# A change to a kernel

A Trainium2 kernel in raw Bass. Each change is traced through the code before it is run; then its result is given, and at the end why.

## The inputs

From the reference program:

~~~python
kernel_name = 'mk_early_fusion_embed_d1_tok_img1024_r4_794f15'
~~~

The reference program's inputs, by name, type and shape:

~~~text
x: float32 [16, 3, 96, 96]
x_txt: int32 [16, 32]
L0_tok_W: float32 [256, 768]
L0_tok_b: float32 [256]
L0_txt_weight_l: float32 [32000, 128]
L0_txt_weight_r: float32 [128, 256]
L0_attn_W_q: float32 [256, 1024]
L0_attn_W_k: float32 [256, 1024]
L0_attn_W_v: float32 [256, 1024]
L0_attn_W_gate: float32 [256, 1024]
L0_attn_b_gate: float32 [1024]
L0_attn_W_o: float32 [1024, 256]
L0_ffn_Wg: float32 [256, 8]
L0_ffn_W1: float32 [8, 256, 512]
L0_ffn_b1: float32 [8, 512]
L0_ffn_W2: float32 [8, 512, 256]
L0_ffn_b2: float32 [8, 256]
~~~

## The kernel

This version passes the check below. Parts that the changes do not touch are left out, as marked.

~~~python
from contextlib import ExitStack
import numpy as np
import concourse.bass as bass
from concourse import mybir
F32 = mybir.dt.float32
F32R = mybir.dt.float32r
I32 = mybir.dt.int32
U32 = mybir.dt.uint32
ALU = mybir.AluOpType
ACT = mybir.ActivationFunctionType
AX_X = mybir.AxisListType.X
P = 128
B, NP, NT = 16, 36, 32
T = NP + NT
TOK = B * T
D, PD = 256, 768
KE = 128
VOCAB = 32000
H, DK = 16, 64
HP = H // 2
E, FH = 8, 512
DC, PC, FC = D // P, PD // P, FH // P
HALF = TOK // 2
GB = 4
G = B // GB
GT = GB * T
HB = B // 2
U_LIMIT = 1e25
LN_EPS = 1e-5
MATS = 4
# ... lines 31 to 40 stand in the diff
        cursor = [16512]
        def sb(name, shape, dt=F32, at=None):
            c = cursor if at is None else at
            t = nc.alloc_sbuf_tensor_at(name, shape, dt, offset=c[0])
            c[0] += -(-int(np.prod(shape[1:])) * 4 // 32) * 32
            assert c[0] <= nc.sbuf_usable_end
            return t
# ... lines 48 to 55 stand in the diff
        ident = sb("ident", [P, P])
        mean_w = sb("mean_w", [P, P])
# ... lines 58 to 60 left out
        btok = sb("btok", [P, DC])
        u_ok = sb("u_ok", [P, B])
# ... lines 63 to 99 stand in the diff
        qA = [sb(f"qA{i}", [P, TOK]) for i in range(2)]
        vb = [sb(f"vb{i}", [P, B, P]) for i in range(2)]
        pb = [sb(f"pb{i}", [P, 2, GT]) for i in range(2)]
        pb_end = cursor[0]
        wraw = [sb(f"wraw{i}", [P, WA + 1]) for i in range(2)]
        bneg = [sb(f"bneg{i}", [P, 1]) for i in range(2)]
# ... lines 106 to 123 stand in the diff
        gx = sb("gx", [P, DC, TOK], at=over)
        gq, ga, gsum, gprod = (sb(n, [P, TOK], at=over) for n in ("gq", "ga", "gsum", "gprod"))
# ... lines 126 to 130 left out
        ps = ctx.enter_context(nc.psum_tensor("ps", [P, 8, 512], F32))
        def slot(k, n=GT):
            return ps[:, 2 * k:2 * k + 2, 0:n]
        def half(t, c, lead=()):
            return t[(slice(None),) + lead + (slice(c * HALF, (c + 1) * HALF),)].rearrange(
                "p (j n) -> p j n", j=2)
        def banks(t):
            return t.rearrange("p (j n) -> p j n", j=2)
# ... lines 139 to 144 left out
        s_wr, s_wo, s_wg = sem("s_wr"), sem("s_wo"), sem("s_wg")
        s_const = sem("s_const")
        s_gt_mm, s_gt = sem("s_gt_mm"), sem("s_gt")
        s_patch_mm, s_text_mm, s_emb, s_txt = sem("s_patch_mm"), sem("s_text_mm"), sem("s_emb"), sem("s_txt")
        s_mean, s_xc, s_sq, s_var, s_std = sem("s_mean"), sem("s_xc"), sem("s_sq"), sem("s_var"), sem("s_std")
        s_rstd, s_xn, s_xnhi, s_xnlo = sem("s_rstd"), sem("s_xn"), sem("s_xnhi"), sem("s_xnlo")
        s_wload = [sem("s_wload0"), sem("s_wload1")]
        s_whi, s_wlo = sem("s_whi"), sem("s_wlo")
        s_proj, s_exp, s_u, s_scan, s_ku = sem("s_proj"), sem("s_exp"), sem("s_u"), sem("s_scan"), sem("s_ku")
        s_uok, s_qraw, s_a, s_qa = sem("s_uok"), sem("s_qraw"), sem("s_a"), sem("s_qa")
# ... lines 155 to 169 stand in the diff
        block = ctx.enter_context(nc.Block())
        def early(n, count):
            return isinstance(n, int) and n < count
# ... lines 173 to 177 left out
        def _(sp):
            sp.dma_start(idx_i[:], x_idx).then_inc(s_idx_in, 16)
            for i in range(EP):
# ... lines 181 to 183 left out
                if i == 0:
                    sp.dma_start(wr[:], w_r).then_inc(s_wr, 16)
                    sp.dma_start(btok[:], b_tok).then_inc(s_wr, 16)
            sp.dma_start(pt[:, 1], patches[1]).then_inc(s_emb_in[EP], 16)
            for hp in range(HP):
                if hp >= 2:
                    sp.wait_ge(s_wlo, hp - 1)
                sp.dma_start(wraw[hp % 2][:], w_attn[hp]).then_inc(s_wload[hp % 2], 16)
# ... lines 192 to 199 stand in the diff
                with sp.Fori(0, HP) as hp:
# ... lines 201 to 222 stand in the diff
                    pe.matmul(dst, slo, mhi[n], start=(i == 0), stop=False)
                    pe.matmul(dst, shi, mlo[n], start=False, stop=False)
                    last = pe.matmul(dst, shi, mhi[n], start=False, stop=(i == len(pairs) - 1))
            return last
        @block.tensor
        def _(pe):
# ... lines 229 to 269 left out
            def project(hp, par, mat, c):
                k = key_slot(hp, c) if mat == KEY else c
                pairs = [(whi[par][:, mat, m, :], wlo[par][:, mat, m, :],
# ... lines 273 to 394 left out
            pe.wait_ge(s_way, 1)
            out_projection(0, 0)
            out_projection(0, 1)
            pe.wait_ge(s_o, 4 * HP)
            pe.wait_ge(s_p, 4 * HP)
            out_projection(1, 0, (0,))
            mean(1, 0)
# ... lines 402 to 477 stand in the diff
                act.wait_ge(s_patch_mm, c + 1)
                for m in range(DC):
# ... lines 480 to 490 left out
            def split_stream(k, c):
                act.wait_ge(s_xn, 2 * k + c + 1)
                act.activation(xnhi[:, :, c * HALF:(c + 1) * HALF], xc[:, c], ACT.Copy).then_inc(s_xnhi, 1)
# ... lines 494 to 501 left out
            def evacuate_gate(hp, par, c):
                tok = slice(c * HALF, (c + 1) * HALF)
# ... lines 504 to 565 left out
            def general():
                with act.Fori(0, HP) as hp:
                    act.wait_ge(s_gw, 16 * hp + 16)
                    act.wait_ge(s_gdone, hp + 1)
                    act.activation(bneg[0][:], wraw[0][:, WA:WA + 1], ACT.Copy, scale=-1.0).then_inc(s_gset, 1)
# ... lines 571 to 575 left out
            act.wait_ge(s_ok, 1)
# ... lines 577 to 631 stand in the diff
            def link(ins):
                links[0] += 1
                ins.then_inc(s_link, 1)
                dve.wait_ge(s_link, links[0])
# ... lines 636 to 660 left out
            def normalise(k, c):
                n = 2 * k + c
                dve.wait_ge(s_std, n + 1)
                dve.reciprocal(rstd(c), std[:, c, :]).then_inc(s_rstd, 1)
                dve.wait_ge(s_rstd, n + 1)
                dve.wait_ge(s_sq, n + 1)
                for m in range(DC):
                    last = dve.tensor_tensor(xc[:, c, m, :], xc[:, c, m, :], rstd(c), ALU.mult)
                last.then_inc(s_xn, 1)
            def split_stream(k, c):
                dve.wait_ge(s_xnhi, 2 * k + c + 1)
                tok = slice(c * HALF, (c + 1) * HALF)
                dve.tensor_tensor(xnlo[:, :, tok], xc[:, c], xnhi[:, :, tok].bitcast(F32), ALU.subtract
                                  ).then_inc(s_xnlo, 1)
            def decay(hp, par):
                for c in range(2):
# ... lines 677 to 685 left out
                    dve.tensor_tensor(half(kU[par], c), slot(key_slot(hp, c)), half(U, c), ALU.mult).then_inc(s_ku, 1)
                dve.wait_ge(s_uok, hp + 1)
                dve.scalar_tensor_tensor(u_ok[:], U[:].rearrange("p (b t) -> p b t", t=T)[:, :, T - 1], U_LIMIT,
                                         u_ok[:], ALU.is_le, ALU.mult).then_inc(s_uok, 1)
# ... lines 690 to 696 stand in the diff
                    dve.wait_ge(s_omm, 4 * a + g - 1)
                dve.tensor_tensor(pb[g % 2][0:T].bitcast(U32), ps[0:T, 4:6, 0:GT].bitcast(U32), causal_bits[0:T],
# ... lines 699 to 770 left out
            dve.drain().then_inc(s_way, 1)
            def residual(c, m):
                dve.wait_ge(s_womm, 2 * c + m + 1)
# ... lines 774 to 805 stand in the diff
            dve.wait_ge(s_exps, 1)
            link(dve.tensor_reduce(rs[:, 1, :], pr[:], AX_X, ALU.add))
# ... lines 808 to 811 left out
            link(last)
            for r in range(RT):
# ... lines 814 to 849 stand in the diff
            pool.memset(mean_w[:], 1.0 / D).then_inc(s_const, 1)
            pool.memset(eps[:], LN_EPS).then_inc(s_const, 1)
            pool.memset(ones[:], 1.0).then_inc(s_const, 1)
            pool.wait_ge(s_const, 4)
            pool.affine_select(out=ident[:], in_=ident[:], compare_op=ALU.not_equal, fill=1.0, base=0,
                               pattern=[[-1, P]], channel_multiplier=1).then_inc(s_const, 1)
            pool.wait_ge(s_idx, 1)
            for g in range(G):
# ... lines 858 to 865 stand in the diff
            pool.memset(first[:].rearrange("p (b t) -> p b t", t=T)[:, :, 0:1], 1.0)
            keep = causal[:].rearrange("p h (b t) -> p (h b) t", t=T)
            pool.affine_select(out=keep, in_=keep, compare_op=ALU.is_ge, fill=0.0, base=0,
                               pattern=[[0, 2 * GB], [1, T]], channel_multiplier=-1).then_inc(s_const, 1)
# ... lines 870 to 874 left out
            def scale_q(hp, par):
                for c in range(2):
                    pool.wait_ge(s_qraw, 2 * hp + 1 + c)
                    pool.wait_ge(s_a, 4 * hp + 2 + 2 * c)
# ... lines 879 to 885 stand in the diff
                scale_q(hp, par)
            split_pair(0, 0)
            pool.wait_ge(s_xnlo, 2)
            pool.memset(u_g[:].rearrange("p (b t) -> p b t", t=T)[:, :, 0:1], 0.0).then_inc(s_first, 1)
# ... lines 890 to 892 left out
            with pool.Fori(2, HP - 2, 2) as i:
                pair_step(i, 0)
# ... lines 895 to 928 stand in the diff
    from concourse.bass_utils import run_bass_kernel_spmd as run
# ... lines 930 to 932 left out
    def rows(w, n):
        w = a(w)
        return w.reshape(n, P, w.shape[-1]).transpose(1, 0, 2)
    mats = [a(w).reshape(DC, P, HP, P).transpose(2, 1, 0, 3).reshape(HP, P, DC * P)
            for w in (L0_attn_W_gate, L0_attn_W_k, L0_attn_W_q, L0_attn_W_v)]
    arrays = {
# ... lines 939 to 945 left out
        "w_o": c(rows(L0_attn_W_o, HP)),
# ... lines 947 to 961 stand in the diff
~~~

## The check

Each version is built for the chip and then run in the instruction-level simulator with its race detector on. The run must end, and the outputs must be finite and agree with the reference within bounds. A version can fail by a data race, a semaphore race, a deadlock, NaN or inf, wrong values, a read of memory that it has not written, or a refusal by the build. The simulator fills memory that was never written with NaN and refuses most reads of bytes that still belong to an earlier tile.

## Change 1, to the kernel above

~~~diff
--- before.py
+++ after.py
@@ -31,10 +31,17 @@
 GATE, KEY, QUERY, VALUE = range(MATS)
 WA = MATS * DC * P
 WF = DC * FH
-FPACK = 2 * WF + FC + DC
 EP = 3
 RT = -(-TOK // P)
-def build(nc, x_idx, patches, w_tok, b_tok, w_l, w_r, w_attn, w_o, w_gate, w_ffn, out, scores_dram):
+DUP = RT * P - TOK
+PICKS = 2
+A = PICKS * RT
+NB = (PICKS * TOK - E) // P + E
+BN = -(-TOK // P)
+XQ = -(-HALF // P)
+XTAIL = HALF - (XQ - 1) * P
+EARLY_W = 3
+def build(nc, x_idx, patches, w_tok, b_tok, w_l, w_r, w_attn, w_o, w_gate, w_ffn, b_ffn, out, xrows):
     with ExitStack() as ctx:
         def sem(name):
             return ctx.enter_context(nc.semaphore(name))
@@ -48,8 +55,10 @@
         hT = sb("hT", [P, DC, TOK])
         xnhi = sb("xnhi", [P, DC, TOK], F32R)
         xnlo = sb("xnlo", [P, DC, TOK], F32R)
+        start_o = cursor[0]
         oT = sb("oT", [P, HP, TOK])
         wo = sb("wo", [P, HP, D])
+        end_o = cursor[0]
         causal = sb("causal", [P, 2, GT])
         causal_bits = sb("causal_bits", [P, 2, GT], U32)
         first = sb("first", [P, HALF])
@@ -63,37 +72,38 @@
         ok_col = sb("ok_col", [P, 1])
         ok_sum = sb("ok_sum", [1, 1], I32)
         wg = sb("wg", [P, DC, E])
-        wghi = sb("wghi", [P, DC, E], F32R)
-        wglo = sb("wglo", [P, DC, E], F32R)
-        iota_e = sb("iota_e", [P, RT, E])
+        tri = sb("tri", [P, P])
+        expert_no = sb("expert_no", [P, PICKS, RT, E])
+        seg = sb("seg", [P, E, A])
+        steps = sb("steps", [P, E, BN - 1])
+        block_start = sb("block_start", [P, NB + 1])
+        block_no = sb("block_no", [P, NB, E])
+        place = sb("place", [P, P])
+        row_no = sb("row_no", [P, PICKS, RT])
+        ones_e = sb("ones_e", [P, E])
+        spare_no = sb("spare_no", [P, 1])
         lgT = sb("lgT", [E, TOK])
         lg = sb("lg", [P, RT, E])
         pr = sb("pr", [P, RT, E])
         top = sb("top", [P, RT, 8])
         topi = sb("topi", [P, RT, 8], U32)
         topf = sb("topf", [P, RT, 8])
-        pick = sb("pick", [P, 2, RT, E])
-        rs = sb("rs", [P, 4, RT])
-        sc = sb("sc", [P, RT, E])
-        scT = sb("scT", [E, TOK])
+        rs = sb("rs", [P, 3, RT])
         idx_i = sb("idx_i", [P, G], I32)
         idx_f = sb("idx_f", [P, G])
         idx_n = sb("idx_n", [P, G])
         idx_u = sb("idx_u", [P, G], U32)
-        start = cursor[0]
+        start_w = cursor[0]
         pt = sb("pt", [P, 2, PC, HB * NP])
         wtok = sb("wtok", [P, PC, D])
         gath = sb("gath", [P, G, KE])
         gT = sb("gT", [P, B * NT])
         wr = sb("wr", [P, D])
-        over = [start]
-        fraw = [sb(f"fraw{i}", [P, FPACK], at=over) for i in range(2)]
-        assert over[0] <= cursor[0]
         start = cursor[0]
         e_g = sb("e_g", [P, TOK])
         u_g = sb("u_g", [P, TOK])
         U = sb("U", [P, TOK])
-        A = sb("A", [P, TOK])
+        invU = sb("invU", [P, TOK])
         qraw = sb("qraw", [P, TOK])
         kU = [sb(f"kU{i}", [P, TOK]) for i in range(2)]
         ln_end = cursor[0]
@@ -106,18 +116,44 @@
         whi = [sb(f"whi{i}", [P, MATS, DC, P], F32R) for i in range(2)]
         wlo = [sb(f"wlo{i}", [P, MATS, DC, P], F32R) for i in range(2)]
         attn_end = cursor[0]
-        over = [start]
-        h1hi = sb("h1hi", [P, 2, FC, HALF], F32R, at=over)
-        h1lo = sb("h1lo", [P, 2, FC, HALF], F32R, at=over)
-        f1hi = [sb(f"f1hi{i}", [P, DC, FH], F32R, at=over) for i in range(2)]
-        f1lo = [sb(f"f1lo{i}", [P, DC, FH], F32R, at=over) for i in range(2)]
-        f2hi = [sb(f"f2hi{i}", [P, FC, D], F32R, at=over) for i in range(2)]
-        f2lo = [sb(f"f2lo{i}", [P, FC, D], F32R, at=over) for i in range(2)]
-        fbias = [sb(f"fbias{i}", [P, FC + DC], at=over) for i in range(2)]
-        hf = [sb(f"hf{i}", [P, HALF], at=over) for i in range(2)]
-        ytmp = [sb(f"ytmp{i}", [P, HALF], at=over) for i in range(2)]
-        scb = [sb(f"scb{i}", [P, TOK], at=over) for i in range(2)]
+        over = [start_w]
+        w1 = sb("w1", [P, E, 2 * WF], at=over)
+        assert EARLY_W * 2 * WF * 4 <= start - start_w
+        bias = sb("bias", [P, E, FH + D], at=over)
+        xrow = sb("xrow", [P, 2, XQ, D], at=over)
+        hrow = sb("hrow", [P, 2, XQ, D], at=over)
         cursor[0] = max(cursor[0], over[0])
+        over = [start_o]
+        share = sb("share", [P, PICKS, RT], at=over)
+        share_hi = sb("share_hi", [P, PICKS, RT], F32R, at=over)
+        share_lo = sb("share_lo", [P, PICKS, RT], F32R, at=over)
+        pick = sb("pick", [P, PICKS, RT, E], at=over)
+        total = sb("total", [P, E, A], at=over)
+        upto = sb("upto", [P, E, A], at=over)
+        more = sb("more", [P, E, BN - 1], at=over)
+        blocks = sb("blocks", [P, 3, E], at=over)
+        pos_e = sb("pos_e", [P, A, E], at=over)
+        pos = sb("pos", [P, A], at=over)
+        reached = sb("reached", [P, A, NB + 1], at=over)
+        reach_n = sb("reach_n", [P, A], at=over)
+        in_block = sb("in_block", [P, A, NB], at=over)
+        at_place = sb("at_place", [P, A, P], F32R, at=over)
+        entry = sb("entry", [P, A, 3, NB], F32R, at=over)
+        table = sb("table", [P, 3, NB], at=over)
+        tab = sb("tab", [P, 1, NB], at=over)
+        shares = sb("shares", [P, NB], at=over)
+        gather_u = sb("gather_u", [P, NB], U32, at=over)
+        scatter_u = sb("scatter_u", [P, NB], U32, at=over)
+        passed = sb("passed", [P, NB, E], at=over)
+        owner = sb("owner", [P, NB], at=over)
+        owner_i = sb("owner_i", [P, NB], I32, at=over)
+        xg = [sb(f"xg{i}", [P, D], at=over) for i in range(2)]
+        xt = [sb(f"xt{i}", [P, D], at=over) for i in range(2)]
+        hb = [sb(f"hb{i}", [P, FH], at=over) for i in range(2)]
+        hr = [sb(f"hr{i}", [P, FH], at=over) for i in range(2)]
+        yb = [sb(f"yb{i}", [P, D], at=over) for i in range(2)]
+        ys = [sb(f"ys{i}", [P, D], at=over) for i in range(2)]
+        assert over[0] <= end_o, (over[0], end_o)
         xc = sb("xc", [P, 2, DC, HALF])
         std = sb("std", [P, 2, HALF])
         over = [start]
@@ -155,15 +191,14 @@
         s_vmm, s_v, s_pmm, s_p, s_omm, s_o = (sem(n) for n in ("s_vmm", "s_v", "s_pmm", "s_p", "s_omm", "s_o"))
         s_okcol, s_okmm, s_ok, s_way = sem("s_okcol"), sem("s_okmm"), sem("s_ok"), sem("s_way")
         s_womm, s_h2 = sem("s_womm"), sem("s_h2")
-        s_wgs, s_lgmm, s_lgt, s_lgtok, s_prob, s_exps, s_sc, s_sctmm, s_sct = (
-            sem(n) for n in ("s_wgs", "s_lgmm", "s_lgt", "s_lgtok", "s_prob", "s_exps", "s_sc", "s_sctmm", "s_sct"))
-        s_scd = sem("s_scd")
-        s_scb = [sem("s_scb0"), sem("s_scb1")]
-        s_fload = [sem("s_fload0"), sem("s_fload1")]
-        s_f1hi, s_f1lo, s_f2hi, s_f2lo = sem("s_f1hi"), sem("s_f1lo"), sem("s_f2hi"), sem("s_f2lo")
-        s_w1mm, s_relu, s_h1hi, s_h1lo = sem("s_w1mm"), sem("s_relu"), sem("s_h1hi"), sem("s_h1lo")
-        s_w2mm, s_comb, s_acc = sem("s_w2mm"), sem("s_comb"), sem("s_acc")
-        s_out = sem("s_out")
+        s_rows_mm, s_rows, s_xrows, s_hrows = sem("s_rows_mm"), sem("s_rows"), sem("s_xrows"), sem("s_hrows")
+        s_lgmm, s_lgt, s_lgtok, s_prob, s_exps = (sem(n) for n in ("s_lgmm", "s_lgt", "s_lgtok", "s_prob", "s_exps"))
+        s_pick, s_count, s_share, s_off, s_place, s_tabmm, s_owner, s_tab = (
+            sem(n) for n in ("s_pick", "s_count", "s_share", "s_off", "s_place", "s_tabmm", "s_owner", "s_tab"))
+        s_experts, s_bias = sem("s_experts"), sem("s_bias")
+        s_gx = [sem("s_gx0"), sem("s_gx1")]
+        s_tx, s_xt, s_up, s_hb, s_th, s_hr, s_dn, s_yb, s_ys, s_added = (
+            sem(n) for n in ("s_tx", "s_xt", "s_up", "s_hb", "s_th", "s_hr", "s_dn", "s_yb", "s_ys", "s_added"))
         s_gw, s_gset, s_gproj, s_gread, s_gterm, s_gbc, s_gdone = (
             sem(n) for n in ("s_gw", "s_gset", "s_gproj", "s_gread", "s_gterm", "s_gbc", "s_gdone"))
         s_link, s_link2, s_first = sem("s_link"), sem("s_link2"), sem("s_first")
@@ -192,8 +227,8 @@
                 if hp == 1:
                     sp.dma_start(wo[:], w_o).then_inc(s_wo, 16)
                     sp.dma_start(wg[:], w_gate).then_inc(s_wg, 16)
-            for e in range(2):
-                sp.dma_start(fraw[e][:], w_ffn[e]).then_inc(s_fload[e], 16)
+            for e in range(EARLY_W):
+                sp.dma_start(w1[:, e], w_ffn[e]).then_inc(s_experts, 16)
             sp.wait_ge(s_ok, 1)
             in_range = sp.value_load(ok_sum[0:1, 0:1], min_val=0, max_val=P)
             with sp.If(in_range < P):
@@ -201,22 +236,22 @@
                     sp.wait_ge(s_gdone, hp + 1)
                     sp.dma_start(wraw[0][:], w_attn[bass.ds(hp, 1)].rearrange("o p n -> (o p) n")
                                  ).then_inc(s_gw, 16)
-            sp.wait_ge(s_sct, 1)
-            sp.dma_start(scores_dram, scT[:]).then_inc(s_scd, 16)
-            sp.wait_ge(s_scd, 16)
-            for e in range(E):
-                if e >= 2:
-                    sp.wait_ge(s_comb, 4 * (e - 1))
-                sp.dma_start(scb[e % 2][:], scores_dram[e:e + 1, :].to_broadcast([P, TOK])
-                             ).then_inc(s_scb[e % 2], 16)
-                if e + 2 < E:
-                    sp.wait_ge(s_f2lo, e + 1)
-                    sp.dma_start(fraw[e % 2][:], w_ffn[e + 2]).then_inc(s_fload[e % 2], 16)
-            for c in range(2):
-                sp.wait_ge(s_acc, 4 * (E - 1) + 2 * (c + 1))
-                sp.dma_start(out[:, :, c * HALF:(c + 1) * HALF],
-                             hT[:, :, c * HALF:(c + 1) * HALF]).then_inc(s_out, 16)
-            sp.wait_ge(s_out, 32)
+            sp.wait_ge(s_way, 1)
+            sp.wait_ge(s_o, 4 * HP)
+            sp.dma_start(w1[:, EARLY_W:], w_ffn[EARLY_W:].rearrange("e p n -> p e n")).then_inc(s_experts, 16)
+            sp.dma_start(bias[:], b_ffn.to_broadcast([P, E * (FH + D)])).then_inc(s_bias, 16)
+            def rows(dram, t, c, done):
+                at = c * HALF
+                sp.dma_start(dram[at:at + (XQ - 1) * P].rearrange("(q p) d -> p q d", p=P), t[:, c, 0:XQ - 1]
+                             ).then_inc(done, 16)
+                sp.dma_start(dram[at + (XQ - 1) * P:at + HALF], t[0:XTAIL, c, XQ - 1]).then_inc(done, 16)
+            for n, (dram, t, c, done) in enumerate(((xrows, xrow, 0, s_xrows), (out, hrow, 0, s_hrows),
+                                                    (out, hrow, 1, s_hrows), (xrows, xrow, 1, s_xrows))):
+                sp.wait_ge(s_rows, n + 1)
+                rows(dram, t, c, done)
+            sp.wait_ge(s_xrows, 64)
+            sp.wait_ge(s_hrows, 64)
+            sp.wait_ge(s_added, 16 * NB)
         def three(pe, outs, pairs):
             for n, dst in enumerate(outs):
                 for i, (shi, slo, mhi, mlo) in enumerate(pairs):
@@ -402,76 +437,115 @@
             out_projection(1, 0, (1,))
             variance(1, 0)
             out_projection(1, 1)
-            def logits():
-                pe.wait_ge(s_wgs, 2)
-                for c in range(2):
-                    for j in range(2):
-                        dst = ps[0:E, 6 - 2 * c + j, 0:GT]
-                        for m in range(DC):
-                            hi, lo = half(xnhi, c, (m,))[:, j, :], half(xnlo, c, (m,))[:, j, :]
-                            pe.matmul(dst, wglo[:, m, :], hi, start=(m == 0), stop=False)
-                            pe.matmul(dst, wghi[:, m, :], lo, start=False, stop=False)
-                            last = pe.matmul(dst, wghi[:, m, :], hi, start=False, stop=(m == DC - 1))
+            def turn_rows(n, src, c, banks3):
+                for q in range(XQ):
+                    w = P if q < XQ - 1 else XTAIL
+                    for m in range(DC):
+                        t0 = (0 if src is xc else c * HALF) + q * P
+                        cols = src[:, c, m, t0:t0 + w] if src is xc else src[:, m, t0:t0 + w]
+                        o = (q % 2) * D + m * P
+                        last = pe.transpose(ps[0:w, banks3[q // 2], o:o + P], cols, ident[:])
+                last.then_inc(s_rows_mm, 1)
+            def logits(c, bank):
+                for j in range(2):
+                    for m in range(DC):
+                        last = pe.matmul(ps[0:E, bank + j, 0:GT], wg[:, m, :], banks(xc[:, c, m, :])[:, j, :],
+                                         start=(m == 0), stop=(m == DC - 1))
                 last.then_inc(s_lgmm, 1)
             def turn_logits():
-                pe.wait_ge(s_lgt, 1)
+                pe.wait_ge(s_lgt, 2)
                 for r in range(RT):
                     t0 = min(r * P, TOK - P)
-                    last = pe.transpose(ps[:, 6, r * E:(r + 1) * E], lgT[:, t0:t0 + P], ident[0:E, 0:E])
+                    last = pe.transpose(ps[:, 2, r * E:(r + 1) * E], lgT[:, t0:t0 + P], ident[0:E, 0:E])
                 last.then_inc(s_lgtok, 1)
-            def up(e, par, c, js=range(FC)):
-                if c == 0:
-                    pe.wait_ge(s_f1lo, e + 1)
-                for j in js:
-                    n = 8 * e + 4 * c + j
-                    if not (early(e, 1) and c == 0 and j < 2):
-                        pe.wait_ge(s_relu, n - 1)
-                    pairs = [(f1hi[par][:, m, j * P:(j + 1) * P], f1lo[par][:, m, j * P:(j + 1) * P],
-                              [half(xnhi, c, (m,))[:, i, :] for i in range(2)],
-                              [half(xnlo, c, (m,))[:, i, :] for i in range(2)]) for m in range(DC)]
-                    three(pe, [ps[:, 2 * (j % 2) + i, 0:GT] for i in range(2)], pairs).then_inc(s_w1mm, 1)
-            def down(e, par, c):
-                if c == 0:
-                    pe.wait_ge(s_f2lo, e + 1)
-                pe.wait_ge(s_h1lo, 8 * e + 4 * c + 4)
+            def turn_x(b, par):
+                pe.wait_ge(s_gx[par], 8 * b + 16 - 8 * par)
+                if not early(b, 2):
+                    pe.wait_ge(s_xt, b - 1)
                 for m in range(DC):
-                    if early(e, 1) and c == 0 and m == 1:
-                        pe.wait_ge(s_prob, 1)
-                    if not (early(e, 1) and c == 0):
-                        pe.wait_ge(s_comb, 4 * e + 2 * c + m - 1)
-                    pairs = [(f2hi[par][:, j, m * P:(m + 1) * P], f2lo[par][:, j, m * P:(m + 1) * P],
-                              [banks(h1hi[:, c, j, :])[:, i, :] for i in range(2)],
-                              [banks(h1lo[:, c, j, :])[:, i, :] for i in range(2)]) for j in range(FC)]
-                    three(pe, [ps[:, 4 + 2 * m + i, 0:GT] for i in range(2)], pairs).then_inc(s_w2mm, 1)
-            def expert_step(e, par):
-                for c in range(2):
-                    down(e, par, c)
-                    up(e + 1, 1 - par, c)
-            pe.wait_ge(s_xnlo, 3)
-            up(0, 0, 0, range(0, 1))
+                    last = pe.transpose(ps[:, 7 * par, m * P:(m + 1) * P], xg[par][:, m * P:(m + 1) * P], ident[:])
+                last.then_inc(s_tx, 1)
+            def expert_of(b):
+                e = b if isinstance(b, int) else b
+                at = owner_i[0:1, b:b + 1] if isinstance(b, int) else owner_i[0:1, bass.ds(b, 1)]
+                return pe.value_load(at, min_val=0, max_val=E - 1)
+            def up(b, par):
+                e = expert_of(b)
+                pe.wait_ge(s_xt, b + 1)
+                if not early(b, 2):
+                    pe.wait_ge(s_hb, b - 1)
+                for m in range(DC):
+                    last = pe.matmul(ps[:, 1 + par, :], xt[par][:, m * P:(m + 1) * P],
+                                     w1[:, bass.ds(e, 1), m * FH:(m + 1) * FH].rearrange("p o n -> p (o n)"),
+                                     start=(m == 0), stop=(m == DC - 1))
+                last.then_inc(s_up, 1)
+            def turn_h(b, par):
+                pe.wait_ge(s_hb, b + 1)
+                if not early(b, 2):
+                    pe.wait_ge(s_hr, b - 1)
+                for j in range(FC):
+                    last = pe.transpose(ps[:, 3 + par, j * P:(j + 1) * P], hb[par][:, j * P:(j + 1) * P], ident[:])
+                last.then_inc(s_th, 1)
+            def down(b, par):
+                e = expert_of(b)
+                pe.wait_ge(s_hr, b + 1)
+                if not early(b, 2):
+                    pe.wait_ge(s_yb, b - 1)
+                for j in range(FC):
+                    last = pe.matmul(ps[:, 5 + par, 0:D], hr[par][:, j * P:(j + 1) * P],
+                                     w1[:, bass.ds(e, 1), WF + j * D:WF + (j + 1) * D].rearrange("p o n -> p (o n)"),
+                                     start=(j == 0), stop=(j == FC - 1))
+                last.then_inc(s_dn, 1)
+            def block_step(b, par):
+                up(b + 1, 1 - par)
+                turn_h(b, par)
+                down(b - 1, 1 - par)
+                turn_x(b + 2, par)
+            pe.wait_ge(s_xn, 3)
+            pe.wait_ge(s_wg, 16)
+            logits(0, 0)
             mean(1, 1)
-            up(0, 0, 0, range(1, 3))
+            turn_rows(0, xc, 0, (2, 3, 6))
             variance(1, 1)
-            up(0, 0, 0, range(3, FC))
-            pe.wait_ge(s_xnlo, 4)
-            logits()
-            up(0, 0, 1)
+            pe.wait_ge(s_lgt, 1)
+            turn_rows(1, hT, 0, (0, 1, 7))
+            pe.wait_ge(s_rows, 1)
+            turn_rows(2, hT, 1, (2, 3, 6))
+            pe.wait_ge(s_xn, 4)
+            logits(1, 4)
+            pe.wait_ge(s_rows, 2)
+            turn_rows(3, xc, 1, (0, 1, 7))
+            pe.wait_ge(s_rows, 3)
             turn_logits()
-            down(0, 0, 0)
-            pe.wait_ge(s_sc, 1)
-            pe.wait_ge(s_relu, 2 * FC)
-            for r in range(RT):
-                last = pe.transpose(ps[0:E, r // 4, (r % 4) * P:(r % 4 + 1) * P], sc[:, r, :], ident[:])
-            last.then_inc(s_sctmm, 1)
-            pe.wait_ge(s_sct, 1)
-            up(1, 1, 0)
-            down(0, 0, 1)
-            up(1, 1, 1)
-            with pe.Fori(1, E - 1, 2) as i:
-                expert_step(i, 1)
-                expert_step(i + 1, 0)
-            for c in range(2):
-                down(E - 1, 1, c)
+            pe.wait_ge(s_pick, 1)
+            picks = pick[:].rearrange("p i r e -> p (i r e)")
+            pe.matmul(ps[:, 4, 0:A * E], tri[:], picks, start=True, stop=True)
+            pe.matmul(ps[:, 5, 0:A * E], mean_w[:], picks, start=True, stop=True).then_inc(s_count, 1)
+            pe.wait_ge(s_place, 2)
+            for a in range(A):
+                last = pe.matmul(ps[:, 6, 0:3 * NB], at_place[:, a, :], entry[:, a].rearrange("p v b -> p (v b)"),
+                                 start=(a == 0), stop=(a == A - 1))
+            last.then_inc(s_tabmm, 1)
+            pe.wait_ge(s_owner, 1)
+            pe.wait_ge(s_experts, 16 * (EARLY_W + 1))
+            turn_x(0, 0)
+            turn_x(1, 1)
+            up(0, 0)
+            up(1, 1)
+            turn_h(0, 0)
+            turn_x(2, 0)
+            block_step(1, 1)
+            block_step(2, 0)
+            with pe.Fori(3, NB - 3, 2) as i:
+                block_step(i, 1)
+                block_step(i + 1, 0)
+            block_step(NB - 3, 1)
+            up(NB - 1, 1)
+            turn_h(NB - 2, 0)
+            down(NB - 3, 1)
+            turn_h(NB - 1, 1)
+            down(NB - 2, 0)
+            down(NB - 1, 1)
         @block.scalar
         def _(act):
             def embed_patches(c):
@@ -577,55 +651,54 @@
             in_range = act.value_load(ok_sum[0:1, 0:1], min_val=0, max_val=P)
             with act.If(in_range < P):
                 general()
-            def split_expert(e, par, fload):
-                act.wait_ge(s_fload[par], fload)
-                if not early(e, 2):
-                    act.wait_ge(s_comb, 4 * e - 4)
-                    act.wait_ge(s_w1mm, 8 * e - 8)
-                act.activation(f1hi[par][:].rearrange("p a n -> p (a n)"), fraw[par][:, 0:WF], ACT.Copy).then_inc(s_f1hi, 1)
-                if not early(e, 2):
-                    act.wait_ge(s_w2mm, 4 * e - 4)
-                act.activation(f2hi[par][:].rearrange("p a n -> p (a n)"), fraw[par][:, WF:2 * WF], ACT.Copy)
-                act.activation(fbias[par][:], fraw[par][:, 2 * WF:FPACK], ACT.Copy).then_inc(s_f2hi, 1)
-            def relu(e, par, c, js=range(FC)):
-                act.wait_ge(s_f2hi, e + 1)
-                for j in js:
-                    n = 8 * e + 4 * c + j
-                    act.wait_ge(s_w1mm, n + 1)
-                    if not (early(e, 1) and c == 0 and j < 2):
-                        act.wait_ge(s_h1lo, n - 1)
-                    act.activation(banks(hf[j % 2][:]), slot(j % 2), ACT.Relu, bias=fbias[par][:, j:j + 1]
-                                   ).then_inc(s_relu, 1)
-            def expert_step(e, par, fload):
-                split_expert(e + 1, 1 - par, fload)
-                for c in range(2):
-                    relu(e + 1, 1 - par, c)
+            def rows(n, t, c, banks3, tail):
+                act.wait_ge(s_rows_mm, n + 1)
+                act.activation(t[:, c, 0:4].rearrange("p (a q) d -> p a (q d)", a=2),
+                               ps[:, banks3:banks3 + 2, :], ACT.Copy)
+                act.activation(t[0:XTAIL, c, 4], ps[0:XTAIL, tail, 0:D], ACT.Copy).then_inc(s_rows, 1)
+            def relu(b, par):
+                act.wait_ge(s_th, b + 1)
+                if not early(b, 2):
+                    act.wait_ge(s_dn, b - 1)
+                act.activation(hr[par][:], ps[:, 3 + par, :], ACT.Relu).then_inc(s_hr, 1)
+            def scale(b, par):
+                act.wait_ge(s_yb, b + 1)
+                if not early(b, 2):
+                    act.wait_ge(s_added, 16 * b - 16)
+                col = shares[:, b:b + 1] if isinstance(b, int) else shares[:, bass.ds(b, 1)]
+                act.activation(ys[par][:], yb[par][:], ACT.Copy, scale=col).then_inc(s_ys, 1)
             load_table(ACT.Sqrt)
-            act.wait_ge(s_wg, 16)
-            act.activation(wghi[:], wg[:], ACT.Copy).then_inc(s_wgs, 1)
-            split_expert(0, 0, 16)
             square(1, 0)
             deviation(1, 0)
-            split_stream(1, 0)
+            act.wait_ge(s_lgmm, 1)
+            act.activation(half(lgT, 0), ps[0:E, 0:2, 0:GT], ACT.Copy).then_inc(s_lgt, 1)
             square(1, 1)
-            relu(0, 0, 0, range(0, 2))
+            rows(0, xrow, 0, 2, 6)
             deviation(1, 1)
             load_table(ACT.Exp)
-            split_stream(1, 1)
-            relu(0, 0, 0, range(2, FC))
-            act.wait_ge(s_lgmm, 1)
-            act.activation(half(lgT, 0), ps[0:E, 6:8, 0:GT], ACT.Copy)
+            rows(1, hrow, 0, 0, 7)
+            rows(2, hrow, 1, 2, 6)
+            act.wait_ge(s_lgmm, 2)
             act.activation(half(lgT, 1), ps[0:E, 4:6, 0:GT], ACT.Copy).then_inc(s_lgt, 1)
-            relu(0, 0, 1)
+            rows(3, xrow, 1, 0, 7)
             act.wait_ge(s_prob, 1)
             act.activation(pr[:], lg[:], ACT.Exp).then_inc(s_exps, 1)
-            act.wait_ge(s_sctmm, 1)
-            act.activation(banks(scT[:, 0:1024]), ps[0:E, 0:2, 0:512], ACT.Copy)
-            act.activation(scT[:, 1024:TOK], ps[0:E, 2, P - (TOK - 1024):P], ACT.Copy).then_inc(s_sct, 1)
-            expert_step(0, 0, 16)
-            with act.Fori(1, E - 1, 2) as i:
-                expert_step(i, 1, 8 * i + 24)
-                expert_step(i + 1, 0, 8 * i + 24)
+            act.wait_ge(s_share, 1)
+            act.activation(share_hi[:], share[:], ACT.Copy).then_inc(s_share, 1)
+            act.wait_ge(s_tab, 3)
+            relu(0, 0)
+            relu(1, 1)
+            scale(0, 0)
+            relu(2, 0)
+            scale(1, 1)
+            with act.Fori(3, NB - 1, 2) as i:
+                relu(i, 1)
+                scale(i - 1, 0)
+                relu(i + 1, 0)
+                scale(i, 1)
+            relu(NB - 1, 1)
+            scale(NB - 2, 0)
+            scale(NB - 1, 1)
         @block.vector
         def _(dve):
             links = [0]
@@ -690,7 +763,7 @@
             def invert(hp, g):
                 if not early(hp, 1):
                     dve.wait_ge(s_qa, 2 * hp - 1 + g // 2)
-                dve.reciprocal(A[:, g * GT:(g + 1) * GT], U[:, g * GT:(g + 1) * GT]).then_inc(s_a, 1)
+                dve.reciprocal(invU[:, g * GT:(g + 1) * GT], U[:, g * GT:(g + 1) * GT]).then_inc(s_a, 1)
             def mask(a, g):
                 dve.wait_ge(s_pmm, 4 * a + g + 1)
                 if not (early(a, 1) and g < 2):
@@ -774,32 +847,15 @@
                 dve.tensor_tensor(half(hT, c, (m,)), half(hT, c, (m,)), slot(2 * c + m), ALU.add).then_inc(s_h2, 1)
             residual(0, 0)
             residual(0, 1)
-            dve.wait_ge(s_wgs, 1)
-            dve.tensor_tensor(wglo[:], wg[:], wghi[:].bitcast(F32), ALU.subtract).then_inc(s_wgs, 1)
             centre(1, 0)
             residual(1, 0)
             normalise(1, 0)
-            split_stream(1, 0)
             residual(1, 1)
             centre(1, 1)
-            def split_hidden(e, c, js=range(FC)):
-                for j in js:
-                    n = 8 * e + 4 * c + j
-                    dve.wait_ge(s_relu, n + 1)
-                    if j == 0 and not early(e, 1):
-                        dve.wait_ge(s_w2mm, 4 * e + 2 * c - 2)
-                    dve.tensor_copy(h1hi[:, c, j, :], hf[j % 2][:]).then_inc(s_h1hi, 1)
-                    dve.wait_ge(s_h1hi, n + 1)
-                    dve.tensor_tensor(h1lo[:, c, j, :], hf[j % 2][:], h1hi[:, c, j, :].bitcast(F32), ALU.subtract
-                                      ).then_inc(s_h1lo, 1)
+            normalise(1, 1)
             def wide(t):
                 return t.unsqueeze(2).to_broadcast([P, RT, E])
-            split_hidden(0, 0, range(0, 2))
-            normalise(1, 1)
-            split_stream(1, 1)
-            split_hidden(0, 0, range(2, FC))
-            split_hidden(0, 1)
-            logits = ps[:, 6, 0:RT * E].rearrange("p (r e) -> p r e", e=E)
+            logits = ps[:, 2, 0:RT * E].rearrange("p (r e) -> p r e", e=E)
             dve.wait_ge(s_lgtok, 1)
             link(dve.tensor_reduce(rs[:, 0, :], logits, AX_X, ALU.max))
             dve.tensor_tensor(lg[:], logits, wide(rs[:, 0, :]), ALU.subtract).then_inc(s_prob, 1)
@@ -814,36 +870,101 @@
                 last = dve.max_index(topi[:, r, :], top[:, r, :], pr[:, r, :])
             link(last)
             link(dve.tensor_copy(topf[:], topi[:]))
+            def by_pick(t):
+                return t[:, :, 0:PICKS].rearrange("p r i -> p i r")
+            link(dve.tensor_tensor(pick[:], expert_no[:],
+                                   by_pick(topf).unsqueeze(3).to_broadcast([P, PICKS, RT, E]), ALU.is_equal))
+            dve.memset(pick[0:DUP, :, RT - 1, :], 0.0).then_inc(s_pick, 1)
             link(dve.tensor_tensor(rs[:, 2, :], top[:, :, 0], top[:, :, 1], ALU.add))
             link(dve.reciprocal(rs[:, 2, :], rs[:, 2, :]))
-            for i in range(2):
-                link(dve.tensor_tensor(rs[:, 3, :], top[:, :, i], rs[:, 2, :], ALU.mult))
-                link(dve.tensor_tensor(pick[:, i], iota_e[:], wide(topf[:, :, i]), ALU.is_equal))
-                link(dve.tensor_tensor(pick[:, i], pick[:, i], wide(rs[:, 3, :]), ALU.mult))
-            def combine(e, par, c):
-                for m in range(DC):
-                    dve.wait_ge(s_w2mm, 4 * e + 2 * c + m + 1)
-                    if not (early(e, 1) and c == 0):
-                        dve.wait_ge(s_acc, 4 * e + 2 * c + m - 1)
-                    dve.scalar_tensor_tensor(banks(ytmp[m][:]), slot(2 + m), fbias[par][:, FC + m:FC + m + 1],
-                                             half(scb[par], c), ALU.add, ALU.mult).then_inc(s_comb, 1)
-            def expert_step(e, par, scb_count):
-                dve.wait_ge(s_scb[par], scb_count)
-                for c in range(2):
-                    combine(e, par, c)
-                    split_hidden(e + 1, c)
-            dve.tensor_tensor(sc[:], pick[:, 0], pick[:, 1], ALU.add).then_inc(s_sc, 1)
-            split_hidden(1, 0)
-            dve.wait_ge(s_scb[0], 16)
-            combine(0, 0, 0)
-            combine(0, 0, 1)
-            split_hidden(1, 1)
-            with dve.Fori(1, E - 1, 2) as i:
-                expert_step(i, 1, 8 * i + 8)
-                expert_step(i + 1, 0, 8 * i + 24)
-            dve.wait_ge(s_scb[1], 16 * (E // 2))
-            for c in range(2):
-                combine(E - 1, 1, c)
+            link(dve.tensor_tensor(share[:], by_pick(top),
+                                   rs[:, 2, :].unsqueeze(1).to_broadcast([P, PICKS, RT]), ALU.mult))
+            dve.memset(share[0:DUP, :, RT - 1], 0.0).then_inc(s_share, 1)
+            dve.wait_ge(s_share, 2)
+            dve.tensor_tensor(share_lo[:], share[:], share_hi[:].bitcast(F32), ALU.subtract).then_inc(s_share, 1)
+            flat = "p e a -> p (e a)"
+            dve.wait_ge(s_count, 1)
+            link(dve.tensor_scalar(total[:], ps[:, 5, 0:A * E].rearrange("p (a e) -> p e a", e=E), float(D), None,
+                                   ALU.mult))
+            link(dve.tensor_tensor_scan(upto[:].rearrange(flat), seg[:].rearrange(flat), total[:].rearrange(flat),
+                                        0.0, ALU.mult, ALU.add))
+            link(dve.tensor_tensor(more[:], upto[:, :, A - 1:A].to_broadcast([P, E, BN - 1]), steps[:], ALU.is_gt))
+            link(dve.tensor_reduce(blocks[:, 0, :], more[:], AX_X, ALU.add))
+            link(dve.tensor_scalar(blocks[:, 0, :], blocks[:, 0, :], 1.0, None, ALU.add))
+            link(dve.tensor_tensor_scan(blocks[:, 1, :], ones_e[:], blocks[:, 0, :], 0.0, ALU.mult, ALU.add))
+            link(dve.tensor_tensor(blocks[:, 1, :], blocks[:, 1, :], blocks[:, 0, :], ALU.subtract))
+            link(dve.tensor_scalar(blocks[:, 2, :], blocks[:, 1, :], float(P), None, ALU.mult))
+            link(dve.tensor_tensor(upto[:], upto[:], total[:], ALU.subtract))
+            link(dve.tensor_tensor(upto[:], upto[:], blocks[:, 2, :].unsqueeze(2).to_broadcast([P, E, A]), ALU.add))
+            link(dve.tensor_tensor(pos_e[:], ps[:, 4, 0:A * E].rearrange("p (a e) -> p a e", e=E),
+                                   upto[:].rearrange("p e a -> p a e"), ALU.add))
+            link(dve.tensor_tensor(pos_e[:], pos_e[:], pick[:].rearrange("p i r e -> p (i r) e"), ALU.mult))
+            link(dve.tensor_reduce(pos[:], pos_e[:], AX_X, ALU.add))
+            link(dve.tensor_tensor(reached[:], pos[:].unsqueeze(2).to_broadcast([P, A, NB + 1]),
+                                   block_start[:].unsqueeze(1).to_broadcast([P, A, NB + 1]), ALU.is_ge))
+            link(dve.tensor_reduce(reach_n[:], reached[:, :, 0:NB], AX_X, ALU.add))
+            link(dve.tensor_scalar(reach_n[:], reach_n[:], -float(P), None, ALU.mult))
+            link(dve.tensor_tensor(pos[:], pos[:], reach_n[:], ALU.add))
+            dve.tensor_tensor(in_block[:], reached[:, :, 0:NB], reached[:, :, 1:NB + 1], ALU.subtract
+                              ).then_inc(s_off, 1)
+            dve.tensor_tensor(at_place[:], place[:].unsqueeze(1).to_broadcast([P, A, P]),
+                              pos[:].unsqueeze(2).to_broadcast([P, A, P]), ALU.is_equal).then_inc(s_place, 1)
+            link(dve.tensor_tensor(passed[:], blocks[:, 1, :].unsqueeze(1).to_broadcast([P, NB, E]), block_no[:],
+                                   ALU.is_le))
+            link(dve.tensor_reduce(owner[:], passed[:], AX_X, ALU.add))
+            dve.tensor_scalar(owner_i[:], owner[:], -1.0, None, ALU.add).then_inc(s_owner, 1)
+            dve.wait_ge(s_tabmm, 1)
+            link(dve.tensor_copy(table[:], ps[:, 6, 0:3 * NB].rearrange("p (v b) -> p v b", b=NB)))
+            dve.tensor_scalar(gather_u[:], table[:, 0, :], -1.0, 0.0, ALU.add, ALU.max).then_inc(s_tab, 1)
+            link(dve.tensor_scalar(tab[:, 0, :], table[:, 0, :], 0.5, None, ALU.is_lt))
+            link(dve.tensor_scalar(tab[:, 0, :], tab[:, 0, :], spare_no[:], -1.0, ALU.mult, ALU.add))
+            dve.tensor_tensor(scatter_u[:], table[:, 0, :], tab[:, 0, :], ALU.add).then_inc(s_tab, 1)
+            dve.tensor_tensor(shares[:], table[:, 1, :], table[:, 2, :], ALU.add).then_inc(s_tab, 1)
+            def copy_x(b, par):
+                dve.wait_ge(s_tx, b + 1)
+                if not early(b, 2):
+                    dve.wait_ge(s_up, b - 1)
+                dve.tensor_copy(xt[par][:], ps[:, 7 * par, 0:D]).then_inc(s_xt, 1)
+            def owner_of(b):
+                at = owner_i[0:1, b:b + 1] if isinstance(b, int) else owner_i[0:1, bass.ds(b, 1)]
+                return dve.value_load(at, min_val=0, max_val=E - 1)
+            def add_b1(b, par):
+                e = owner_of(b)
+                dve.wait_ge(s_up, b + 1)
+                if not early(b, 2):
+                    dve.wait_ge(s_th, b - 1)
+                dve.tensor_tensor(hb[par][:], ps[:, 1 + par, :],
+                                  bias[:, bass.ds(e, 1), 0:FH].rearrange("p o n -> p (o n)"), ALU.add
+                                  ).then_inc(s_hb, 1)
+            def add_b2(b, par):
+                e = owner_of(b)
+                dve.wait_ge(s_dn, b + 1)
+                if not early(b, 2):
+                    dve.wait_ge(s_ys, b - 1)
+                dve.tensor_tensor(yb[par][:], ps[:, 5 + par, 0:D],
+                                  bias[:, bass.ds(e, 1), FH:FH + D].rearrange("p o n -> p (o n)"), ALU.add
+                                  ).then_inc(s_yb, 1)
+            def block_step(b, par):
+                add_b1(b + 1, 1 - par)
+                add_b2(b - 1, 1 - par)
+                copy_x(b + 2, par)
+            dve.wait_ge(s_owner, 1)
+            dve.wait_ge(s_bias, 16)
+            copy_x(0, 0)
+            copy_x(1, 1)
+            add_b1(0, 0)
+            add_b1(1, 1)
+            copy_x(2, 0)
+            block_step(1, 1)
+            block_step(2, 0)
+            with dve.Fori(3, NB - 3, 2) as i:
+                block_step(i, 1)
+                block_step(i + 1, 0)
+            block_step(NB - 3, 1)
+            add_b1(NB - 1, 1)
+            add_b2(NB - 3, 1)
+            add_b2(NB - 2, 0)
+            add_b2(NB - 1, 1)
         @block.gpsimd
         def _(pool):
             pool.memset(ident[:], 0.0).then_inc(s_const, 1)
@@ -858,8 +979,6 @@
                 pool.indirect_dma_start(out=gath[:, g, :], out_offset=None, in_=w_l,
                                         in_offset=bass.IndirectOffsetOnAxis(ap=idx_u[:, g:g + 1], axis=0),
                                         bounds_check=VOCAB - 1).then_inc(s_gath, 16)
-            pool.iota(iota_e[:], pattern=[[0, RT], [1, E]], base=0, channel_multiplier=0,
-                      allow_small_or_imprecise_dtypes=True)
             pool.memset(first[:], 0.0)
             pool.memset(causal[:], 1.0).then_inc(s_link2, 1)
             pool.wait_ge(s_link2, 1)
@@ -879,7 +998,7 @@
                     if c == 0 and not early(hp, 2):
                         pool.wait_ge(s_pmm, 4 * hp - 4)
                     tok = slice(c * HALF, (c + 1) * HALF)
-                    pool.tensor_tensor(qA[par][:, tok], qraw[:, tok], A[:, tok], ALU.mult).then_inc(s_qa, 1)
+                    pool.tensor_tensor(qA[par][:, tok], qraw[:, tok], invU[:, tok], ALU.mult).then_inc(s_qa, 1)
             def pair_step(hp, par, tail=False):
                 if not tail:
                     split_pair(hp + 1, 1 - par)
@@ -895,34 +1014,59 @@
                 pair_step(i + 1, 1)
             pair_step(HP - 2, 0)
             pair_step(HP - 1, 1, tail=True)
-            def split_expert(e, par):
-                pool.wait_ge(s_f1hi, e + 1)
-                pool.tensor_tensor(f1lo[par][:].rearrange("p a n -> p (a n)"), fraw[par][:, 0:WF],
-                                   f1hi[par][:].bitcast(F32).rearrange("p a n -> p (a n)"), ALU.subtract
-                                   ).then_inc(s_f1lo, 1)
-                pool.wait_ge(s_f2hi, e + 1)
-                pool.tensor_tensor(f2lo[par][:].rearrange("p a n -> p (a n)"), fraw[par][:, WF:2 * WF],
-                                   f2hi[par][:].bitcast(F32).rearrange("p a n -> p (a n)"), ALU.subtract
-                                   ).then_inc(s_f2lo, 1)
-            def accumulate(e, c):
-                for m in range(DC):
-                    q = 4 * e + 2 * c + m
-                    pool.wait_ge(s_comb, q + 1)
-                    if not early(e, 1):
-                        pool.wait_ge(s_acc, q - 3)
-                    pool.tensor_tensor(hT[:, m, c * HALF:(c + 1) * HALF], hT[:, m, c * HALF:(c + 1) * HALF],
-                                       ytmp[m][:], ALU.add).then_inc(s_acc, 1)
-            def expert_step(e, par):
-                split_expert(e + 1, 1 - par)
-                for c in range(2):
-                    accumulate(e, c)
-            split_expert(0, 0)
-            expert_step(0, 0)
-            with pool.Fori(1, E - 1, 2) as i:
-                expert_step(i, 1)
-                expert_step(i + 1, 0)
-            for c in range(2):
-                accumulate(E - 1, c)
+            def iota(t, pattern, base, step=0):
+                return pool.iota(t, pattern=pattern, base=base, channel_multiplier=step,
+                                 allow_small_or_imprecise_dtypes=True)
+            iota(expert_no[:], [[0, PICKS], [0, RT], [1, E]], 0)
+            iota(steps[:], [[0, E], [P, BN - 1]], P)
+            iota(block_start[:], [[P, NB + 1]], 0)
+            iota(block_no[:], [[1, NB], [0, E]], 0)
+            iota(place[:], [[1, P]], -P)
+            iota(row_no[:, :, 0:RT - 1], [[0, PICKS], [P, RT - 1]], 1, 1)
+            iota(row_no[:, :, RT - 1:RT], [[0, PICKS], [0, 1]], TOK - P + 1, 1)
+            iota(spare_no[:], [[0, 1]], TOK + 1, 1)
+            pool.memset(ones_e[:], 1.0)
+            pool.memset(seg[:], 1.0)
+            pool.memset(tri[:], 1.0).then_inc(s_link2, 1)
+            pool.wait_ge(s_link2, 2)
+            pool.memset(seg[:, :, 0:1], 0.0)
+            pool.memset(row_no[0:DUP, :, RT - 1:RT], 0.0)
+            pool.affine_select(out=tri[:], in_=tri[:], compare_op=ALU.is_gt, fill=0.0, base=0,
+                               pattern=[[1, P]], channel_multiplier=-1).then_inc(s_const, 1)
+            pool.wait_ge(s_off, 1)
+            pool.wait_ge(s_share, 3)
+            pool.wait_ge(s_const, 7)
+            def per_block(t):
+                return t.rearrange("p i r -> p (i r)").unsqueeze(2).to_broadcast([P, A, NB])
+            pool.tensor_tensor(entry[:, :, 0, :], in_block[:], per_block(row_no[:]), ALU.mult)
+            pool.tensor_tensor(entry[:, :, 1, :], in_block[:], per_block(share_hi[:].bitcast(F32)), ALU.mult)
+            pool.tensor_tensor(entry[:, :, 2, :], in_block[:], per_block(share_lo[:].bitcast(F32)), ALU.mult
+                               ).then_inc(s_place, 1)
+            def gather(b):
+                par = b % 2
+                if b >= 2:
+                    pool.wait_ge(s_tx, b - 1)
+                pool.indirect_dma_start(out=xg[par][:], out_offset=None, in_=xrows,
+                                        in_offset=bass.IndirectOffsetOnAxis(ap=gather_u[:, b:b + 1], axis=0),
+                                        bounds_check=TOK - 1).then_inc(s_gx[par], 16)
+            def scatter(b):
+                if b >= 1:
+                    pool.wait_ge(s_added, 16 * b)
+                pool.wait_ge(s_ys, b + 1)
+                pool.indirect_dma_start(out=out,
+                                        out_offset=bass.IndirectOffsetOnAxis(ap=scatter_u[:, b:b + 1], axis=0),
+                                        in_=ys[b % 2][:], in_offset=None, bounds_check=TOK + P - 1,
+                                        compute_op=ALU.add).then_inc(s_added, 16)
+            pool.wait_ge(s_tab, 1)
+            pool.wait_ge(s_xrows, 64)
+            for b in range(4):
+                gather(b)
+            pool.wait_ge(s_tab, 2)
+            pool.wait_ge(s_hrows, 64)
+            for b in range(NB):
+                scatter(b)
+                if b + 4 < NB:
+                    gather(b + 4)
 def kernel(x, x_txt, L0_tok_W, L0_tok_b, L0_txt_weight_l, L0_txt_weight_r, L0_attn_W_q, L0_attn_W_k, L0_attn_W_v,
            L0_attn_W_gate, L0_attn_b_gate, L0_attn_W_o, L0_ffn_Wg, L0_ffn_W1, L0_ffn_b1, L0_ffn_W2, L0_ffn_b2):
     import concourse.bacc as bacc
@@ -947,15 +1091,14 @@
         "w_gate": c(rows(L0_ffn_Wg, DC)),
         "w_ffn": np.concatenate([
             a(L0_ffn_W1).reshape(E, DC, P, FH).transpose(0, 2, 1, 3).reshape(E, P, WF),
-            a(L0_ffn_W2).reshape(E, FC, P, D).transpose(0, 2, 1, 3).reshape(E, P, WF),
-            a(L0_ffn_b1).reshape(E, FC, P).transpose(0, 2, 1),
-            a(L0_ffn_b2).reshape(E, DC, P).transpose(0, 2, 1)], axis=2),
+            a(L0_ffn_W2).reshape(E, FC, P, D).transpose(0, 2, 1, 3).reshape(E, P, WF)], axis=2),
+        "b_ffn": np.concatenate([a(L0_ffn_b1), a(L0_ffn_b2)], axis=1).reshape(1, E * (FH + D)),
     }
     nc = bacc.Bacc("TRN2", target_bir_lowering=False, num_devices=1)
     ins = {n: nc.dram_tensor(n, v.shape, mybir.dt.from_np(v.dtype), kind="ExternalInput").ap()
            for n, v in arrays.items()}
-    out = nc.dram_tensor("out", (P, DC, TOK), F32, kind="ExternalOutput").ap()
-    scores = nc.dram_tensor("scores", (E, TOK), F32, kind="Internal").ap()
-    build(nc, **ins, out=out, scores_dram=scores)
+    out = nc.dram_tensor("out", (TOK + P, D), F32, kind="ExternalOutput").ap()
+    xrows = nc.dram_tensor("xrows", (TOK, D), F32, kind="Internal").ap()
+    build(nc, **ins, out=out, xrows=xrows)
     got = run(nc, [arrays], core_ids=[0]).results[0]["out"]
-    return got.transpose(1, 0, 2).reshape(D, B, T).transpose(1, 2, 0)
+    return got[:TOK].reshape(B, T, D)
~~~

### Trace

1. Hunks in order.
 - Constants: RT=9, DUP=64, PICKS=2, A=18, NB=24, BN=9, XQ=5, XTAIL=32.
 - Allocation: oT and wo are overlaid; w1, bias, xrow and hrow start at start_w; new constant tables `tri`, `expert_no`, `seg`, `steps`, `block_start`, `block_no`, `place`, `row_no`, `ones_e`, `spare_no`.
 - Semaphores: expert set replaced (s_pick, s_count, s_off, s_place, s_tab, s_gx and others).
 - SP: three early w1 loads, late weight load, row stores.
 - PE: row turns, fp32 logits, counting, table matmul, block pipeline.
 - ACT: `rows`, `relu`, `scale`. DVE: routing arithmetic and block adds; A renamed invU.
 - Pool: `iota_e` removed from the early part; new tables after the last pair_step; entry, gathers, scatters.
 - Host: layout of w_ffn, b_ffn, out and xrows.

2. Overlay over oT/wo. oT is 34816 bytes and wo 8192, 43008 together. The new buffers run: share trio 288, pick to 864, upto to 2016, reached to 4864, in_block to 6688, at_place to 15904, entry to 21088, owner_i to 22720, xg to 24768, hr to 35008, ys to 39104. That fits the assert. The first overwrite is pick, after `dve.wait_ge(s_lgtok, 1)`, which PE raises after all out_projections. MATMULs complete in program order on PE (the Trainium skill's TensorE page), so the oT readers are done.

3. Overlay at start_w. w1 is 65536, bias 24576, xrow and hrow 10240 each: 110592 bytes against the embedding and attention area 25088+84608=109696. Before, the expert area reached 85056 past start; now it reaches 85504, while the constants lose scT (4352) and others. Space shrinks overall. Early w1 takes 24576 of 25088 and follows waits up to s_wlo 6, long after the embedding matmuls. The late load follows `sp.wait_ge(s_way, 1)` and `sp.wait_ge(s_o, 4 * HP)`, so attention readers are finished. Where the LN scratch lies is in left-out lines.

4. Row turns. Order on PE: xc half 0 to banks 2,3,6; hT half 0 to 0,1,7; hT half 1 to 2,3,6 after s_rows 1; xc half 1 to 0,1,7 after s_rows 2. ACT drains in the same order with n=0..3, and SP stores in the same order. Each tail is q=4, w=32, column 0 of the third bank, matching `t[0:XTAIL, c, 4]`. turn_logits into bank 2 waits s_rows 3. The banks of mean(1,1) and variance(1,1) are left out, so nothing rests on them. The s_lgt and s_lgmm waits form no cycle.

5. Who writes the constant tables before they are read? DVE runs `link(dve.tensor_tensor(pick[:], expert_no[:], ...` after s_lgtok. expert_no is written by Pool: `iota(expert_no[:], [[0, PICKS], [0, RT], [1, E]], 0)`, after `pair_step(HP - 1, 1, tail=True)`. That iota has no increment. The first increments behind it are s_link2 at tri's memset, awaited in the printed code by Pool itself, and s_const at affine_select.

6. Does some wait carry that to DVE? s_const counts ident, mean_w, eps and ones (4), the ident select (5), causal (6), tri (7). The only printed wait for 7 is `pool.wait_ge(s_const, 7)`. Left-out lines are unchanged from a version whose count ended at 6, so a wait for 7 there would have hung it. A wait for 6 or less is met before the iotas. s_qa from the last scale_q is also earlier in Pool's program than the iotas.

7. The path through Pool's later signals: Pool next runs `pool.wait_ge(s_off, 1)`, then raises s_place after the three entry products. s_off is raised by DVE after it has read seg, steps, ones_e and block_start; place and block_no are read just after, still without a wait on Pool. The chain therefore runs from DVE to Pool and cannot order those reads. DVE waits on s_share 2 and s_count 1, raised by ACT and PE. PE's count matmuls wait only `pe.wait_ge(s_pick, 1)`, raised by DVE.

8. PE has the same gap: `pe.matmul(ps[:, 4, 0:A * E], tri[:], picks, ...` reads tri, which Pool finishes with the increment to 7. PE waits s_pick only, so the read of tri is unordered too. By contrast spare_no is read after s_tabmm, which follows `pe.wait_ge(s_place, 2)`, which needs Pool's product after its s_const wait; that read is ordered. In the removed code iota_e stood before causal's increment to 6, inside an early handshake; the move lost that cover.

9. Would timing hide it? Pool becomes free after the last scale_q, while PE still has attention, out_projection and LN ahead. The tables are probably complete in time, so values would likely be right and unwritten bytes unlikely to be read. The race detector looks for ordering, and the Trainium skill's architecture page says engines synchronize only through semaphores.

10. Block pipeline. NB=24; loops cover 3..20, then block 21, then the tail. gather b waits s_tx b-1, so each s_gx semaphore holds one transfer at a time: b=0 needs 16, b=1 needs 8+16-8=16, b=2 needs 32. xt, hb, hr, yb and ys each wait on their reader two blocks back. ys reuse waits s_added 16b-16, which covers scatter b-2. No cycle appears.

11. Semaphore checks. s_share goes DVE 1, ACT 2, DVE 3, each behind a wait for the previous. s_place 2 needs both DVE and Pool. s_experts 64 counts all four loads. No ambiguous wait is found.

12. Padding entries add share 0 times y to spare rows 1088 to 1215 of out, which no line initialises. That could turn up NaN, but it comes after the routing arithmetic and depends on what out holds at the start.

13. Ranking: the unordered reads of expert_no, seg, steps, block_start, block_no, place and ones_e by DVE, and of tri by PE, exist on every schedule and come first, at the pick computation. The uninitialised spare rows come later. A build refusal over the register-indexed operands remains possible but no line shows one. The forecast is a data race between Pool's table writes and DVE or PE reads.

Verdict before the run: it fails with a data race (chance of passing: 8 in 100).

### Result

The version failed with a data race.

~~~text
RaceCondition: Single-core race (core 0)
READ(expert_no_68) without proper synchronization with prior op WRITE(expert_no_68) which is Pool instruction #44, but this READ is only synchronized with Pool instructions through #43.
Prior Instruction I-3823 :  PL Iota out=[dt.float32@expert_no_68_set:[[144, 128], [1, 144]]] pattern=[[0, 2], [0, 9], [1, 8]] base=0 channel_multiplier=0 
Current Instruction I-3277 : DVE TensorTensor wait:S[s_link]>=10 out=[dt.float32@pick_121_set:[[144, 128], [1, 144]]] in=[dt.float32@expert_no_68_set:[[144, 128], [1, 144]], dt.float32@topf_82_set:[[72, 128], [1, 2], [8, 9], [0, 8]]] op=AluOpType.is_equal  update:S[s_link]++1
~~~

## Trying a fix

Steps 5 to 8 found it: Pool instruction #44 is the `expert_no` iota, while the DVE TensorTensor writing `pick` was synchronized with Pool only through #43. One DVE wait for `s_const` 7 covers every table; PE's read of `tri` follows through `s_pick`.

~~~diff
--- before.py
+++ after.py
@@ -873,4 +873,5 @@
             def by_pick(t):
                 return t[:, :, 0:PICKS].rearrange("p r i -> p i r")
+            dve.wait_ge(s_const, 7)
             link(dve.tensor_tensor(pick[:], expert_no[:],
                                    by_pick(topf).unsqueeze(3).to_broadcast([P, PICKS, RT, E]), ALU.is_equal))
~~~

The seventh `s_const` increment comes from the `affine_select` of `tri`, behind every iota and memset of the tables, so all DVE table reads follow them, and PE's matmul follows through `s_pick`. Pool reaches that increment before its wait for `s_off`, so no cycle forms. The risk lies in what the first fault hid: the register-indexed block pipeline, the indirect transfers, and the spare rows of `out`, which no line initialises. Counts there recount correctly, so a pass is favoured. Chance of passing: 77 in 100.

The patched version passed the check.

The run confirms that one DVE wait, placed before the first table read, orders the DVE reads and, through `s_pick`, PE's read of `tri`; it was not run on a chip. It cures the fault and keeps the whole change. `pick` now also waits for the `tri` select, which DVE itself does not read. The doubts about the block pipeline and the spare rows drew no objection from the check. The check asks for no further mend.

## Why change 1 failed

The deciding rule comes from the Trainium skill's architecture page: engines synchronize only through semaphores. Before the change, the iota of `iota_e` stood ahead of the sixth `s_const` increment, which likely covered it through a left-out wait. Count 7 covers the new tables because each Q7 core is strict FIFO and an instruction completes when all eight cores are done. A chip lacks the order too and could read stale tables; the late read may hide it (not run).

The trace in hindsight. Steps 5 to 7 decided it, and they hold: the iota without an increment, the wait for 7 printed on Pool alone, and `s_off` running the other way.

Step 6 argues about left-out waits from the earlier count ending at 6, and step 8's early handshake for `iota_e` rests on unprinted waits; the message bears out the missing order for DVE. Step 8's race on `tri` is not named in the message. The patched version has no wait of PE's own for `tri`: `s_pick`, raised after DVE's wait, carries the order.

Step 10's loop range of 3 to 20 holds for PE and DVE only: ACT's loop `act.Fori(3, NB - 1, 2)` runs `relu` for blocks 3 to 22 and `scale` for blocks 2 to 21.

Step 12's uninitialised spare rows remain in the patched version, so the check does not object. Step 12 also leaves out that the host returns `got[:TOK]`, so what the spare rows hold does not reach the returned result; step 13's doubt about a build refusal is settled the same way. What those rows hold on a chip was not run.

To carry over. When constant tables are added or moved on one engine's queue, find for each other engine that reads them a wait ahead of the read, its own or one carried through another engine's signal, on a semaphore that a compute instruction or a drain of the writing engine raises at or after the last write of the tables it reads. A handshake raised before the write does not cover the read, and neither does a wait made by the writing engine alone, unless a later signal from it reaches the reader before the read, as `s_place` does for `spare_no`.
